# A change to a kernel

A Trainium2 kernel in raw Bass for eight cores. Each change is traced through the code before it is run; then its result is given, and at the end why.

## The inputs

From the reference program:

~~~python
kernel_name = 'mk_seq_postln_d1_jaxref_1024_450b25'
~~~

The reference program's inputs, by name, type and shape, before any split over the cores:

~~~text
L0_attn_input_tensor: float32 [8, 4096, 1024]
L0_attn_ln_gamma: float32 [1024]
L0_attn_ln_beta: float32 [1024]
L0_attn_W_in: float32 [1024, 4232]
L0_attn_b_in: float32 [4232]
L0_attn_A_log: float32 [8]
L0_attn_D_skip: float32 [8]
L0_attn_dt_bias: float32 [8]
L0_attn_W_out: float32 [2048, 1024]
L0_attn_b_out: float32 [1024]
L0_ffn_U1: float32 [1024, 256]
L0_ffn_V1: float32 [256, 4096]
L0_ffn_b1: float32 [4096]
L0_ffn_U2: float32 [4096, 256]
L0_ffn_V2: float32 [256, 1024]
L0_ffn_b2: float32 [1024]
~~~

## The kernel

This version passes the check below. Parts that the changes do not touch are left out, as marked.

~~~python
import numpy as np
from contextlib import ExitStack
import concourse.bass as bass
import concourse.mybir as mybir
from concourse.bass import AP
from concourse.bass_utils import run_bass_kernel_spmd
F32 = mybir.dt.float32
I32 = mybir.dt.int32
AF = mybir.ActivationFunctionType
ALU = mybir.AluOpType
D = 1024
SEQ = 4096
HEADS = 8
T = 512
NT = SEQ // T
NC = 4
EPS = 1e-5
RING = 6
WZ, WX, WO, WU2, WU1, WV1, WV2, WP = 0, 16, 32, 48, 56, 58, 66, 68
TZ, TX, TO = WZ, WX, WO
TP = 48
PAIR = {1: 4, 2: 5, 3: 3, 4: 0, 5: 1, 6: 6, 7: 2}
RAW = {1: 0, 2: 2, 6: 3}
COMB = {4: 0, 5: 1, 7: 2, 3: 3}
def build_nc():
    nc = bass.Bass("TRN2", target_bir_lowering=False)
    ctx = ExitStack()
    def din(name, shape):
        return nc.dram_tensor(name, shape, F32, kind="ExternalInput")
    dx = din("x", [SEQ, D])
    dxf = din("xf", [8, 128, SEQ])
    dw = din("wst", [84, 128, 1024])
# ... lines 33 to 50 left out
    dout = nc.dram_tensor("out", [SEQ, D], F32, kind="ExternalOutput")
    dscr = nc.dram_tensor("scr", [2, 8, T], F32, kind="Internal")
    dwt = nc.dram_tensor("wt", [64, 128, 1024], F32, kind="Internal")
    def sb(name, *shape):
        return ctx.enter_context(nc.sbuf_tensor(name, list(shape), F32))
# ... lines 56 to 59 left out
    xs = [sb("xs0", 128, NC, 512), sb("xs1", 128, NC, 512)]
    M = [sb("M0", 128, 2, 2, 384), sb("M1", 128, 2, 2, 384)]
    W = sb("W", 128, 2, 384)
    abc = sb("abc", 128, 2, T)
    S = sb("S", 128, 4608)
    MV = [sb("MV0", 128, T), sb("MV1", 128, T)]
# ... lines 66 to 68 left out
    ring = sb("ring", 128, RING, 1024)
    wbc = sb("wbcS", 128, 8, 128)
    wdt = sb("wdtS", 128, 8, 8)
    PT = sb("PT", 128, 2, T)
    Hs = sb("Hs", 128, 4, T)
# ... lines 74 to 85 left out
    b1 = sb("b1S", 128, 32)
# ... lines 87 to 105 left out
    hp = [S[:, 3072 + i * 768:3072 + (i + 1) * 768].rearrange("p (a b) -> p a b", a=3) for i in range(2)]
    tw = [S[:, i * 2048:(i + 1) * 2048].rearrange("p (a b) -> p a b", a=4) for i in range(2)]
    tw += [uT[1][:, i * 4:(i + 1) * 4, :] for i in range(2)]
    Wf = xst[1]
    Rb, Mb = xst[0][:, 0:512], xst[0][:, 512:1024]
    QT = PT
    PS = ctx.enter_context(nc.psum_tensor("PS", [128, 4096], F32))
    def ps(bank, n=512, off=0, p0=0, pn=128):
        return PS[p0:p0 + pn, bank * 512 + off:bank * 512 + off + n]
    def sem(name):
        return ctx.enter_context(nc.semaphore(name))
    pe_lnb, pe_dt, pe_bc, pe_z, pe_atm, pe_btm, pe_g = (
        sem(n) for n in ("pe_lnb", "pe_dt", "pe_bc", "pe_z", "pe_atm", "pe_btm", "pe_g"))
    pe_t, pe_p, pe_h, pe_q, pe_f, pe_xs, pe_y, pe_hinc, pe_o = (
        sem(n) for n in ("pe_t", "pe_p", "pe_h", "pe_q", "pe_f", "pe_xs", "pe_y", "pe_hinc", "pe_o"))
    pe_zp, pe_xp, pe_op, pe_xw = (sem(n) for n in ("pe_zp", "pe_xp", "pe_op", "pe_xw"))
    v_u = sem("v_u")
    v_pro, v_st, v_dg, v_na, v_bc, v_a, v_stk, v_gb = (
        sem(n) for n in ("v_pro", "v_st", "v_dg", "v_na", "v_bc", "v_a", "v_stk", "v_gb"))
    v_x1T, v_e, v_mv, v_m, v_qt, v_xs, v_f, v_out, v_g, v_h, v_o, v_x1 = (
        sem(n) for n in ("v_x1T", "v_e", "v_mv", "v_m", "v_qt", "v_xs", "v_f", "v_out", "v_g", "v_h",
                         "v_o", "v_x1"))
    v_zc, v_xp, v_op, v_s3, v_sy, v_su, v_hp = (
        sem(n) for n in ("v_zc", "v_xp", "v_op", "v_s3", "v_sy", "v_su", "v_hp"))
    s_pro, s_l, s_w, s_z, s_e, s_mv, s_p, s_gelu, s_rm, s_uT, s_zc = (
        sem(n) for n in ("s_pro", "s_l", "s_w", "s_z", "s_e", "s_mv", "s_p", "s_gelu", "s_rm", "s_uT", "s_zc"))
    g_bw, g_b2, g_tw = (sem(n) for n in ("g_bw", "g_b2", "g_tw"))
    d_res, d_out, d_scr, d_r, d_xf, d_abc = (
        sem(n) for n in ("d_res", "d_out", "d_scr", "d_r", "d_xf", "d_abc"))
    d_xst = [sem("d_xst%d" % i) for i in range(2)]
    d_tl, d_ts = ([sem("%s%d" % (n, i)) for i in range(4)] for n in ("d_tl", "d_ts"))
    d_w = [sem("d_w%d" % i) for i in range(RING)]
    d_late, d_xf0 = sem("d_late"), sem("d_xf0")
    d_row = [sem("d_row%d" % i) for i in range(NC)]
    n_res, n_late = 12, 6
    d_ts_all = [16 * (6 + 4)] * 4
    def zbase(j, q):
        return 28 * (j - 1) + 7 * q
    def xbase(j, g):
        return 14 * (j - 1) + 7 * g
    def z_weights(j, q, ns):
        return [((dw, WZ + 4 * q + RAW[n]) if n in RAW else (dwt, TZ + 4 * q + COMB[n]), pe_zp, zbase(j, q) + n)
                for n in ns]
    def o_weights(j, q, ns):
        return [((dw, WO + 4 * q + RAW[n]) if n in RAW else (dwt, TO + 4 * q + COMB[n]), pe_op, zbase(j, q) + n)
                for n in ns]
    def x_weights(j, g, ns):
        out = []
        for n in ns:
            for h in range(2):
                if n in RAW:
                    place = (dw, WX + 8 * g + 4 * h + RAW[n])
                else:
                    place = (dwt, TX + 8 * g + 4 * h + COMB[n])
                out.append((place, pe_xp, xbase(j, g) + n))
        return out
    first, rest = (1, 2, 3, 4), (5, 6, 7)
    stream = []
# ... lines 164 to 172 left out
    for j in range(1, NT + 1):
        if j < NT:
            stream += z_weights(j, 0, first + rest)
        stream += [((dw, WU1 + i), pe_p, 2 * j) for i in range(2)]
        for p in range(16):
            if p % 2 == 0:
                stream += [((dw, WV1 + p // 2), pe_h, 32 * (j - 1) + 2 * p + 4)]
            if p:
                stream += [((None, p - 1), pe_q, 16 * (j - 1) + p)]
        stream += [((None, 15), pe_q, 16 * j)]
        if j < NT:
            stream += x_weights(j, 0, (1,))
        stream += [((dw, WV2 + i), pe_f, 4 * j) for i in range(2)]
# ... lines 186 to 188 left out
            stream += x_weights(j, 1, first + rest) + o_weights(j, 1, first + rest)
            stream += z_weights(j, 3, first + rest)
            stream += o_weights(j, 2, first + rest) + o_weights(j, 3, first + rest)
    landings, landed = [0] * RING, []
    for n, ((tensor, _), _, _) in enumerate(stream):
        landings[n % RING] += 16 if tensor else 32
        landed.append(landings[n % RING])
    def sync_program(e):
        for dst, src in (
            (ident[:], dident.ap()), (ones[:], dones.ap()), (gam[:], dgam.ap()), (bet[:], dbet.ap()),
            (wdt[:], dwdt.ap()), (wbc[:], dwbc.ap()), (bdt[:], dbdt.ap()), (dtb[:], ddtb.ap()),
            (Acol[:], dalog.ap()), (bBs[:], dbB.ap()), (bCs[64:128], dbC.ap()), (bz[:], dbz.ap()),
        ):
            e.dma_start(out=dst, in_=src).then_inc(d_res, 16)
        for n, ((tensor, place), _, _) in enumerate(stream):
            if n == n_first:
                for i in range(4):
                    e.wait_ge(d_ts[i], d_ts_all[i])
            if n == RING:
                for dst, src in (
                    (mask[:], dmask.ap()), (Dbc[:], AP(ddsk, 0, [[0, 128], [1, 8]])),
                    (bxb[:], AP(dbx, 0, [[0, 128], [1, 2048]])), (bob[:], AP(dbo, 0, [[0, 128], [1, 1024]])),
                    (b2b[:], AP(db2, 0, [[0, 128], [1, 1024]])), (b1[:], db1.ap()),
                ):
                    e.dma_start(out=dst, in_=src).then_inc(d_late, 16)
            if n >= RING:
                _, done, count = stream[n - RING]
                e.wait_ge(done, count)
            if tensor is None:
                e.dma_start(out=ring[:, n % RING, 0:512],
                            in_=AP(dwt, (TP + place) * 131072, [[1024, 128], [1, 512]])).then_inc(d_w[n % RING], 16)
                e.dma_start(out=ring[:, n % RING, 512:896],
                            in_=AP(dw, (WP + place) * 131072, [[1024, 128], [1, 384]])).then_inc(d_w[n % RING], 16)
                continue
            e.dma_start(out=ring[:, n % RING], in_=AP(tensor, place * 131072, [[1024, 128], [1, 1024]])).then_inc(
                d_w[n % RING], 16)
        e.wait_ge(d_out, 16 * NC * NT)
    def tensor_program(e):
        taken = 0
        def slot():
            nonlocal taken
            n = taken
            taken += 1
            e.wait_ge(d_w[n % RING], landed[n])
            return ring[:, n % RING]
        def ln_broadcast(j):
# ... lines 235 to 273 left out
        def operand(n, a, combined, k, half):
            if n in (1, 2):
                return a[:, k + half * (n - 1), 0:256]
            if n in (5, 7):
                return a[:, k + (half if n == 7 else 0), 256:512]
            return combined[{4: 0, 3: 1, 6: 2}[n]][:, k, :]
# ... lines 280 to 364 left out
        def ffn(j):
# ... lines 366 to 379 left out
            for mt in range(2):
# ... lines 381 to 383 left out
                    mm = e.matmul(ps(4 + mt), w[k // 4][:, o:o + 128], x1T[:, k, :], start=(k == 0), stop=(k == 7))
                mm.then_inc(pe_p, 1)
            e.wait_ge(s_p, 2 * j + 2)
            w1, w2 = {}, {}
            def hidden(m):
                if m % 4 == 0:
                    w1[m // 4] = slot()
                if m >= 4:
                    e.wait_ge(s_gelu, 32 * j + m - 3)
                for k in range(2):
                    o = (m % 4) * 256 + k * 128
                    mm = e.matmul(ps(m % 4), w1[m // 4][:, o:o + 128], PT[:, k, :], start=(k == 0), stop=(k == 1))
                mm.then_inc(pe_h, 1)
            def second(p):
                w = slot()
                e.wait_ge(v_hp, 16 * j + p + 1)
                for n in (1, 2, 7, 3, 4, 5, 6):
                    o = PAIR[n] * 128
                    mm = e.matmul(ps(4 + (n - 1) // 2, 256, (n - 1) % 2 * 256), w[:, o:o + 128],
                                  operand(n, Hs[:, 2 * (p % 2):2 * (p % 2) + 2], hp[p % 2], 0, 1)
                                  if n in (1, 2, 5, 7) else hp[p % 2][:, {4: 0, 3: 1, 6: 2}[n], :],
                                  start=(p == 0 and n in (1, 3, 5, 7)), stop=(p == 15), skip_group_check=True)
                mm.then_inc(pe_q, 1)
            hidden(0)
            hidden(1)
            for p in range(1, 16):
                hidden(2 * p)
                hidden(2 * p + 1)
                second(p - 1)
            second(15)
        def ffn_out(j):
            w = [slot(), slot()]
            e.wait_ge(v_qt, j + 1)
            for c in range(NC):
                if c >= 2:
                    e.wait_ge(v_f, 4 * j + c - 1)
                for n2 in range(2):
                    for k2 in range(2):
                        mm = e.matmul(ps(4 + 2 * (c % 2) + n2), QT[:, k2, c * 128:(c + 1) * 128],
                                      w[k2][:, n2 * 512:(n2 + 1) * 512], start=(k2 == 0), stop=(k2 == 1))
                mm.then_inc(pe_f, 1)
# ... lines 425 to 569 left out
    def vector_program(e):
# ... lines 571 to 586 left out
        def ln_rows(c, done):
            e.drain()
            for i in range(2):
                for h in range(2):
                    e.bn_stats(bst[:, c + i, h, :], r[:, c + i, h * 512:(h + 1) * 512])
            e.drain()
            for i in range(2):
                e.bn_aggr(mv[:, c + i, :], bst[:, c + i, :, :].rearrange("p a b -> p (a b)"))
            rsqrt(slice(c, c + 2))
            for i in range(c, c + 2):
                e.tensor_scalar(r[:, i, :], r[:, i, :], mv[:, i, 0:1], rs[:, i:i + 1],
                                ALU.subtract, ALU.mult).then_inc(done, 1)
        def row_stats(j, c):
            if j:
                e.wait_ge(d_xst[c % 2], 16 * (2 * (j - 1) + c // 2 + 1))
                rows = xst[c % 2][:]
            else:
                e.wait_ge(d_row[c], 16)
                rows = r[:, c, :]
            for i in range(2):
                st = e.bn_stats(bst[:, c, i, :], rows[:, i * 512:(i + 1) * 512])
            if j:
                st.then_inc(v_st, 1)
        def row_scales(j):
            e.drain()
            for c in range(NC):
                e.bn_aggr(mv[:, c, :], bst[:, c, :, :].rearrange("p a b -> p (a b)"))
            rsqrt(slice(0, NC))
            e.scalar_tensor_tensor(nm[:], mv[:, :, 0], -1.0, rs[:], ALU.mult, ALU.mult)
            e.drain()
        def row_diagonals(j):
            if j == 0:
                e.wait_ge(d_res, 16 * n_res)
            e.drain()
            for c in range(NC):
                e.tensor_scalar_mul(Wf[:, c * 128:(c + 1) * 128], ident[:], rs[:, c:c + 1])
            for c in range(NC):
                dg = e.tensor_scalar_mul(Wf[:, 512 + c * 128:512 + (c + 1) * 128], ident[:], nm[:, c:c + 1])
            dg.then_inc(v_dg, 1)
        def ln1(j):
            for c in range(NC):
                row_stats(j, c)
            row_scales(j)
            row_diagonals(j)
# ... lines 631 to 662 left out
        def columns(j):
            if j == 0:
                e.wait_ge(d_late, 16 * n_late)
            e.wait_ge(pe_btm, j + 1)
            if j:
                e.wait_ge(g_bw, 4 * j)
            e.tensor_copy(Btm[:], ps(4, 256).rearrange("p (a b) -> p a b", a=NC))
            e.wait_ge(pe_g, j + 1)
            e.tensor_tensor(Gm[:, 0, :], ps(7, 384), mask[:], ALU.mult)
            e.tensor_tensor(Gm[:, 1, :], ps(5, 384), mask[:], ALU.mult)
            e.wait_ge(pe_atm, j + 1)
            e.tensor_copy(atm[:], ps(6, 384).rearrange("p (a b) -> p a b", a=NC))
            e.drain().then_inc(v_gb, 1)
        def differences(j, q):
            n = 4 * j + q
            m = M[q % 2]
            e.wait_ge(d_abc, 16 * (n + 1))
            if n >= 2:
                e.wait_ge(pe_y, 2 * n - 2)
            for b in range(2):
                for hh in range(2):
                    h, t0 = 2 * q + hh, b * 256
                    e.tensor_scalar(m[:, b, hh, 0:256], abc[:, hh, t0:t0 + 256],
                                    atm[:, 2 * b, 32 + h:33 + h], 0.0, ALU.subtract, ALU.min)
                    dif = e.tensor_scalar(m[:, b, hh, 256:384], abc[:, hh, t0 + 128:t0 + 256],
                                          atm[:, 2 * b + 1, 32 + h:33 + h], 0.0, ALU.subtract, ALU.min)
            dif.then_inc(v_e, 1)
        def masks(j, q, b):
            n = 4 * j + q
            m = M[q % 2]
            e.drain()
            for hh in range(2):
                h = 2 * q + hh
                e.tensor_scalar_mul(W[:, hh, 0:256], Gm[:, b, 0:256], atm[:, 2 * b, h:h + 1])
                e.tensor_scalar_mul(W[:, hh, 256:384], Gm[:, b, 256:384], atm[:, 2 * b + 1, h:h + 1])
            e.drain()
            if b == 0:
                e.wait_ge(s_e, n + 1)
            e.tensor_tensor(m[:, b], m[:, b], W[:], ALU.mult)
            e.drain()
            for hh in range(2):
                h = 2 * q + hh
                for o in (0, 256):
                    dd = e.scalar_tensor_tensor(m[:, b, hh, o:o + 128], ident[:], Dbc[:, h:h + 1],
                                                m[:, b, hh, o:o + 128], ALU.mult, ALU.add)
            dd.then_inc(v_m, 1)
        def carries(j, q):
            e.wait_ge(s_mv, 4 * j + q + 1)
            e.tensor_copy(el[q % 2][:], MV[q % 2][:, 255:512:256])
            e.drain()
            e.tensor_tensor(MV[q % 2][:], MV[q % 2][:], C2[:], ALU.mult).then_inc(v_mv, 1)
        def all_masks(j, q):
            differences(j, q)
            carries(j, q)
            masks(j, q, 0)
            masks(j, q, 1)
# ... lines 719 to 743 left out
        def x_sum(j, g, n):
            e.wait_ge(pe_xp, xbase(j, g) + n)
            bank = 0 if n in (1, 3, 5, 7) else 2
            p = PS[:, bank * 512:(bank + 2) * 512].rearrange("p (a b) -> p a b", a=2)
            fh, c = {1: (0, 0), 2: (0, 0), 3: (1, 0), 4: (1, 2), 5: (1, 2), 6: (1, 0), 7: (0, 2)}[n]
            dst = xs[fh][:, c:c + 2, :]
            if n in (1, 3, 4, 7):
                bias = bxb[:, (2 * g + fh) * 512:(2 * g + fh + 1) * 512]
                for i in range(2):
                    ev = e.tensor_tensor(dst[:, i, :], p[:, i, :], bias, ALU.add)
            else:
                e.drain()
                ev = e.tensor_tensor(dst, p, dst, ALU.add)
            ev.then_inc(v_xp, 1)
# ... lines 758 to 779 left out
        def scaled(j, i):
            u = uT[j % 2][:, 2 * i:2 * i + 2, :]
            e.tensor_tensor(u, u, Rb.unsqueeze(1).broadcast_to([128, 2, 512]), ALU.mult)
            e.drain()
            e.tensor_tensor(u, u, Mb.unsqueeze(1).broadcast_to([128, 2, 512]), ALU.add).then_inc(v_u, 1)
# ... lines 785 to 806 left out
        def o_out(j, q, c):
            e.wait_ge(pe_o, 16 * j + 4 * q + c + 1)
            e.tensor_tensor(r[:, c, :], PS[:, 2 * (c % 2) * 512:2 * (c % 2) * 512 + 1024], r[:, c, :],
                            ALU.add).then_inc(v_o, 1)
        def ffn_sum(j, c):
            e.wait_ge(pe_f, 4 * j + c + 1)
            e.wait_ge(g_b2, 4 * j + c + 1)
            b0 = 2048 + 1024 * (c % 2)
            e.drain()
            e.tensor_tensor(r[:, c, :], PS[:, b0:b0 + 1024], r[:, c, :], ALU.add).then_inc(v_f, 1)
        def x1_copies(j):
            for f in range(8):
                e.wait_ge(pe_t, 8 * j + f + 1)
                e.tensor_copy(uT[j % 2][:, f, :], ps(f % 4)).then_inc(v_x1T, 1)
        def hidden_parts(j, p):
            h, o = Hs[:, 2 * (p % 2):2 * (p % 2) + 2], hp[p % 2]
            a11, a12, a21, a22 = h[:, 0, 0:256], h[:, 1, 0:256], h[:, 0, 256:512], h[:, 1, 256:512]
            e.wait_ge(s_gelu, 32 * j + 2 * p + 2)
            if 16 * j + p >= 2:
                e.wait_ge(pe_q, 16 * j + p - 1)
            e.tensor_tensor(o[:, 0], a21, a22, ALU.add)
            e.drain()
            e.tensor_tensor(o[:, 1], o[:, 0], a11, ALU.subtract)
            e.tensor_tensor(a21, a11, a21, ALU.subtract)
            e.drain()
            e.tensor_tensor(o[:, 2], a12, o[:, 1], ALU.subtract).then_inc(v_hp, 1)
        def q_copies(j):
            e.wait_ge(pe_q, 16 * (j + 1))
            def p(n):
                return ps(4 + (n - 1) // 2, 256, (n - 1) % 2 * 256)
            q11, q12, q21, q22 = QT[:, 0, 0:256], QT[:, 1, 0:256], QT[:, 0, 256:512], QT[:, 1, 256:512]
            e.tensor_copy(q11, p(1))
            e.drain()
            e.tensor_tensor(q12, p(3), q11, ALU.add)
            e.drain()
            e.tensor_tensor(q22, p(5), q12, ALU.add)
            e.tensor_tensor(q11, p(2), q11, ALU.add)
            e.drain()
            e.tensor_tensor(q21, p(7), q22, ALU.add)
            e.tensor_tensor(q12, p(4), q12, ALU.add)
            e.drain()
            e.tensor_tensor(q22, p(4), q22, ALU.add)
            e.tensor_tensor(q12, p(6), q12, ALU.add)
            e.drain().then_inc(v_qt, 1)
# ... lines 851 to 918 left out
        for j in range(1, NT):
# ... lines 920 to 923 left out
            columns(j)
            x1_copies(j - 1)
            differences(j, 0)
            hidden_parts(j - 1, 0)
            carries(j, 0)
            hidden_parts(j - 1, 1)
            masks(j, 0, 0)
            hidden_parts(j - 1, 2)
            masks(j, 0, 1)
            hidden_parts(j - 1, 3)
            differences(j, 1)
            for i in range(4):
                hidden_parts(j - 1, 4 + i)
                if j + 1 < NT:
                    row_stats(j + 1, i)
            hidden_parts(j - 1, 8)
            if j + 1 < NT:
                row_scales(j + 1)
            hidden_parts(j - 1, 9)
            if j + 1 < NT:
                row_diagonals(j + 1)
            for p in range(10, 16):
                hidden_parts(j - 1, p)
            q_copies(j - 1)
            x_sum(j, 0, 1)
            ffn_sum(j - 1, 0)
# ... lines 950 to 1027 left out
        j = NT - 1
        ln_rows(2, v_x1)
        x1_copies(j)
        for p in range(16):
            hidden_parts(j, p)
        q_copies(j)
        ffn_sum(j, 0)
        ffn_sum(j, 1)
# ... lines 1036 to 1039 left out
    def scalar_program(e):
        def ln_copies(j):
            e.wait_ge(pe_lnb, j + 1)
            e.activation(Rb, ps(6), AF.Identity)
            e.activation(Mb, ps(7), AF.Identity).then_inc(s_rm, 1)
        def affine(j):
            for f in range(8):
                e.wait_ge(v_u, 4 * j + f // 2 + 1)
                e.activation(uT[j % 2][:, f, :], uT[j % 2][:, f, :], AF.Identity, scale=gam[:, f:f + 1],
                             bias=bet[:, f:f + 1]).then_inc(s_uT, 1)
        def silu(q):
            for i in range(4):
                ft = 4 * q + i
                e.wait_ge(pe_z, ft + 1)
                e.activation(sz[q % 2][:, i, :], ps(i % 2), AF.Silu, bias=bz[:, ft:ft + 1]).then_inc(s_z, 1)
# ... lines 1055 to 1080 left out
        def softplus(j):
            e.wait_ge(v_na, j + 1)
            e.activation(dtl, dtn, AF.Exp)
            e.drain()
            e.activation(dtl, dtl, AF.Ln, bias=ones[64:72, 0:1]).then_inc(s_l, 1)
        def step_weights(j):
            e.wait_ge(v_a, j + 1)
            for b in range(2):
                bs = slice(b * 256, (b + 1) * 256)
                wx = e.activation(wT[:, bs], aT[:, bs], AF.Exp, scale=-1.0, bias=aT[:, b * 256 + 255:b * 256 + 256])
            wx.then_inc(s_w, 1)
        def hidden(j):
            for mt in range(2):
                e.wait_ge(pe_p, 2 * j + mt + 1)
                e.activation(PT[:, mt, :], ps(4 + mt), AF.Identity).then_inc(s_p, 1)
            for m in range(32):
                n = 32 * j + m
                e.wait_ge(pe_h, n + 1)
                if n >= 4:
                    e.wait_ge(pe_q, n // 2 - 1)
                e.activation(Hs[:, m % 4], ps(m % 4), AF.Gelu_apprx_tanh, bias=b1[:, m:m + 1]).then_inc(s_gelu, 1)
        e.dma_start(out=uT[0][:], in_=AP(dxf, 0, [[SEQ, 128], [128 * SEQ, 8], [1, T]])).then_inc(d_xf0, 16)
        e.wait_ge(d_res, 16 * n_res)
        e.activation(Acol[:], Acol[:], AF.Exp).then_inc(s_pro, 1)
        ln_copies(0)
        affine(0)
# ... lines 1107 to 1144 left out
    def gpsimd_program(e):
# ... lines 1146 to 1155 left out
        def load_features(j):
            if j >= 2:
                e.wait_ge(pe_p, 2 * (j - 1))
            else:
                for i in range(2, 4):
                    e.wait_ge(d_ts[i], d_ts_all[i])
            e.dma_start(out=uT[j % 2][:], in_=AP(dxf, j * T, [[SEQ, 128], [128 * SEQ, 8], [1, T]])).then_inc(d_xf, 16)
# ... lines 1163 to 1169 left out
        def weighted_b(j, q):
            n = 4 * j + q
            if q == 0:
                e.wait_ge(v_gb, j + 1)
            if n >= 2:
                e.wait_ge(pe_hinc, 2 * n - 2)
            for c in range(NC):
                for hh in range(2):
                    h = 64 + 2 * q + hh
                    bw = e.tensor_scalar(Bw[q % 2][:, c, hh, :], Btm[:, c, :], atm[:, c, h:h + 1], None, ALU.mult)
            bw.then_inc(g_bw, 1)
        def parts(i):
            place = 4 * (i // 2) * 131072 + i % 2 * 512
            raw = AP(dw, place, [[1024, 128], [131072, 4], [1, 512]])
            if i < 24:
                return raw, [AP(dwt, place, [[1024, 128], [131072, 4], [1, 512]])]
            return raw, [AP(dwt, (TP + 4 * (i - 24)) * 131072 + c * 128, [[1024, 128], [131072, 4], [1, 128]])
                         for c in range(4)]
        def load_part(i):
            if i >= 4:
                e.wait_ge(d_ts[i % 4], 16 * (i // 4))
            e.dma_start(out=tw[i % 4], in_=parts(i)[0]).then_inc(d_tl[i % 4], 16)
        def combine(i):
            t = tw[i % 4]
            if i + 2 < 28:
                load_part(i + 2)
            e.wait_ge(d_tl[i % 4], 16 * (i // 4 + 1))
            e.tensor_tensor(t[:, 0], t[:, 1], t[:, 0], ALU.subtract)
            e.tensor_tensor(t[:, 1], t[:, 3], t[:, 1], ALU.subtract).then_inc(g_tw, 1)
            e.wait_ge(g_tw, 3 * i + 1)
            e.tensor_tensor(t[:, 3], t[:, 3], t[:, 0], ALU.subtract).then_inc(g_tw, 1)
            e.wait_ge(g_tw, 3 * i + 2)
            e.tensor_tensor(t[:, 2], t[:, 2], t[:, 3], ALU.subtract).then_inc(g_tw, 1)
            e.wait_ge(g_tw, 3 * i + 3)
            stores = parts(i)[1]
            for c, out in enumerate(stores):
                src = t if len(stores) == 1 else t[:, c].rearrange("p (a b) -> p a b", a=4)
                e.dma_start(out=out, in_=src).then_inc(d_ts[i % 4], 16)
        def spread_first(j):
            e.wait_ge(v_a, j + 1)
            e.dma_start(out=dscr.ap()[j % 2], in_=aT[:]).then_inc(d_scr, 16)
            e.wait_ge(d_scr, 16 * (j + 1))
            spread(j, 0)
        def store(j):
            for c in range(NC):
                e.wait_ge(v_out, 4 * j + c + 1)
                e.dma_start(out=AP(dout, (j * T + c * 128) * D, [[D, 128], [1, D]]), in_=r[:, c, :]).then_inc(d_out, 16)
        def load_residual(j):
            e.wait_ge(d_out, 16 * NC * j)
            e.dma_start(out=r[:], in_=AP(dx, j * T * D, [[D, 128], [128 * D, NC], [1, D]])).then_inc(d_r, 16)
        def add_b2(j):
            e.wait_ge(pe_t, 8 * (j + 1))
            for c in range(NC):
                e.tensor_tensor(r[:, c, :], r[:, c, :], b2b[:], ALU.add).then_inc(g_b2, 1)
# ... lines 1224 to 1243 left out
            combine(i)
        load_features(1)
        weighted_b(0, 3)
        for j in range(1, NT):
            spread_first(j)
            weighted_b(j, 0)
            spread(j, 1)
# ... lines 1251 to 1272 left out
def _prep_shared(L0_attn_W_in, L0_attn_b_in, L0_attn_A_log, L0_attn_D_skip,
# ... lines 1274 to 1280 left out
    wz = W[:, 0:2048].reshape(2, 4, 128, 4, 2, 256).transpose(3, 0, 4, 2, 1, 5).reshape(16, 128, 1024)
    wx = W[:, 2048:4096].reshape(2, 2, 2, 128, 2, 2, 512).transpose(4, 1, 0, 5, 3, 2, 6).reshape(16, 128, 1024)
    wo = f(L0_attn_W_out).reshape(4, 2, 2, 128, 2, 512).transpose(0, 1, 4, 3, 2, 5).reshape(16, 128, 1024)
    u1 = f(L0_ffn_U1).reshape(2, 4, 128, 256).transpose(0, 2, 1, 3).reshape(2, 128, 1024)
    v1 = f(L0_ffn_V1).reshape(2, 128, 8, 4, 128).transpose(2, 1, 3, 0, 4).reshape(8, 128, 1024)
    u2 = f(L0_ffn_U2).reshape(2, 8, 2, 128, 2, 128).transpose(0, 2, 4, 3, 1, 5).reshape(8, 128, 1024)
    up = f(L0_ffn_U2).reshape(16, 2, 128, 2, 128)
    wp = np.zeros((16, 128, 1024), np.float32)
    for i, (kh, fh) in enumerate(((0, 0), (1, 0), (1, 1))):
        wp[:, :, i * 128:(i + 1) * 128] = up[:, kh, :, fh, :]
    v2 = f(L0_ffn_V2).reshape(2, 128, 1024)
    m["wst"] = c(np.concatenate([wz, wx, wo, u2, u1, v1, v2, wp], axis=0))
    m["wbc"] = c(W[:, 4096:4224].reshape(8, 128, 128).transpose(1, 0, 2))
    m["wdt"] = c(W[:, 4224:4232].reshape(8, 128, 8).transpose(1, 0, 2))
    m["bz"] = c(b[0:2048].reshape(16, 128).T)
# ... lines 1296 to 1333 left out
~~~

## The check

Each version is built for the chip and then run in the instruction-level simulator with its race detector on. The run must end, and the outputs must be finite and agree with the reference within bounds. A version can fail by a data race, a semaphore race, a deadlock, NaN or inf, wrong values, a read of memory that it has not written, or a refusal by the build. The simulator fills memory that was never written with NaN and refuses most reads of bytes that still belong to an earlier tile.

## Change 1, to the kernel above

~~~diff
--- before.py
+++ after.py
@@ -16,10 +16,14 @@
 NC = 4
 EPS = 1e-5
 RING = 6
-WZ, WX, WO, WU2, WU1, WV1, WV2, WP = 0, 16, 32, 48, 56, 58, 66, 68
+WZ, WX, WO, WU2, WV1, WU1, WV2, WP, WH = 0, 16, 32, 48, 56, 64, 66, 68, 76
 TZ, TX, TO = WZ, WX, WO
-TP = 48
-PAIR = {1: 4, 2: 5, 3: 3, 4: 0, 5: 1, 6: 6, 7: 2}
+TP, TH = 48, 56
+H_ORDER = ((1, 4, 3), (2, 5, 6, 7))
+H_AT = {1: 0, 4: 256, 3: 512, 2: 0, 6: 256, 5: 512, 7: 768}
+U_ORDER = ((1, 2, 7), (3, 4, 5, 6))
+U_AT = {1: 0, 2: 256, 7: 512, 6: 0, 4: 256, 5: 512, 3: 768}
+H_FIRST = (3, 1, 0, 2)
 RAW = {1: 0, 2: 2, 6: 3}
 COMB = {4: 0, 5: 1, 7: 2, 3: 3}
 def build_nc():
@@ -109,6 +113,8 @@
     Wf = xst[1]
     Rb, Mb = xst[0][:, 0:512], xst[0][:, 512:1024]
     QT = PT
+    hb = [Hs, xs[0]]
+    sp = [xs[1][:, 0, 0:256], xs[1][:, 0, 256:512], xs[1][:, 1, 0:256], xs[1][:, 1, 256:512]]
     PS = ctx.enter_context(nc.psum_tensor("PS", [128, 4096], F32))
     def ps(bank, n=512, off=0, p0=0, pn=128):
         return PS[p0:p0 + pn, bank * 512 + off:bank * 512 + off + n]
@@ -118,17 +124,18 @@
         sem(n) for n in ("pe_lnb", "pe_dt", "pe_bc", "pe_z", "pe_atm", "pe_btm", "pe_g"))
     pe_t, pe_p, pe_h, pe_q, pe_f, pe_xs, pe_y, pe_hinc, pe_o = (
         sem(n) for n in ("pe_t", "pe_p", "pe_h", "pe_q", "pe_f", "pe_xs", "pe_y", "pe_hinc", "pe_o"))
-    pe_zp, pe_xp, pe_op, pe_xw = (sem(n) for n in ("pe_zp", "pe_xp", "pe_op", "pe_xw"))
+    pe_zp, pe_xp, pe_op, pe_xw, pe_hp = (sem(n) for n in ("pe_zp", "pe_xp", "pe_op", "pe_xw", "pe_hp"))
     v_u = sem("v_u")
     v_pro, v_st, v_dg, v_na, v_bc, v_a, v_stk, v_gb = (
         sem(n) for n in ("v_pro", "v_st", "v_dg", "v_na", "v_bc", "v_a", "v_stk", "v_gb"))
     v_x1T, v_e, v_mv, v_m, v_qt, v_xs, v_f, v_out, v_g, v_h, v_o, v_x1 = (
         sem(n) for n in ("v_x1T", "v_e", "v_mv", "v_m", "v_qt", "v_xs", "v_f", "v_out", "v_g", "v_h",
                          "v_o", "v_x1"))
-    v_zc, v_xp, v_op, v_s3, v_sy, v_su, v_hp = (
-        sem(n) for n in ("v_zc", "v_xp", "v_op", "v_s3", "v_sy", "v_su", "v_hp"))
-    s_pro, s_l, s_w, s_z, s_e, s_mv, s_p, s_gelu, s_rm, s_uT, s_zc = (
-        sem(n) for n in ("s_pro", "s_l", "s_w", "s_z", "s_e", "s_mv", "s_p", "s_gelu", "s_rm", "s_uT", "s_zc"))
+    v_zc, v_xp, v_op, v_s3, v_sy, v_su, v_hp, v_hc, v_sp = (
+        sem(n) for n in ("v_zc", "v_xp", "v_op", "v_s3", "v_sy", "v_su", "v_hp", "v_hc", "v_sp"))
+    s_pro, s_l, s_w, s_z, s_e, s_mv, s_p, s_gelu, s_rm, s_uT, s_zc, s_hc = (
+        sem(n) for n in ("s_pro", "s_l", "s_w", "s_z", "s_e", "s_mv", "s_p", "s_gelu", "s_rm", "s_uT", "s_zc",
+                         "s_hc"))
     g_bw, g_b2, g_tw = (sem(n) for n in ("g_bw", "g_b2", "g_tw"))
     d_res, d_out, d_scr, d_r, d_xf, d_abc = (
         sem(n) for n in ("d_res", "d_out", "d_scr", "d_r", "d_xf", "d_abc"))
@@ -138,11 +145,19 @@
     d_late, d_xf0 = sem("d_late"), sem("d_xf0")
     d_row = [sem("d_row%d" % i) for i in range(NC)]
     n_res, n_late = 12, 6
-    d_ts_all = [16 * (6 + 4)] * 4
+    part_buffer = [i % 4 if i < 28 else i % 2 for i in range(32)]
+    stores_of = [1 if i < 24 else 2 for i in range(32)]
+    loads_to = [16 * part_buffer[:i + 1].count(part_buffer[i]) for i in range(32)]
+    stores_before = [16 * sum(stores_of[k] for k in range(i) if part_buffer[k] == part_buffer[i]) for i in range(32)]
+    d_ts_all = [16 * sum(stores_of[k] for k in range(32) if part_buffer[k] == b) for b in range(4)]
     def zbase(j, q):
         return 28 * (j - 1) + 7 * q
     def xbase(j, g):
         return 14 * (j - 1) + 7 * g
+    def hbase(j, d):
+        return 49 * j + 7 * (d - 1)
+    def hsums(j, d):
+        return 21 * j + 3 * (d - 1)
     def z_weights(j, q, ns):
         return [((dw, WZ + 4 * q + RAW[n]) if n in RAW else (dwt, TZ + 4 * q + COMB[n]), pe_zp, zbase(j, q) + n)
                 for n in ns]
@@ -174,12 +189,12 @@
         if j < NT:
             stream += z_weights(j, 0, first + rest)
         stream += [((dw, WU1 + i), pe_p, 2 * j) for i in range(2)]
-        for p in range(16):
-            if p % 2 == 0:
-                stream += [((dw, WV1 + p // 2), pe_h, 32 * (j - 1) + 2 * p + 4)]
-            if p:
-                stream += [((None, p - 1), pe_q, 16 * (j - 1) + p)]
-        stream += [((None, 15), pe_q, 16 * j)]
+        stream += [(("first", 0), pe_h, 4 * j)]
+        for d in range(1, 9):
+            for i in range(2):
+                if d < 8:
+                    stream += [(("hidden", (d, i)), pe_hp, hbase(j - 1, d) + (3, 7)[i])]
+                stream += [(("second", (d - 1, i)), pe_q, 16 * (j - 1) + 2 * d - 1 + i)]
         if j < NT:
             stream += x_weights(j, 0, (1,))
         stream += [((dw, WV2 + i), pe_f, 4 * j) for i in range(2)]
@@ -189,9 +204,27 @@
             stream += x_weights(j, 1, first + rest) + o_weights(j, 1, first + rest)
             stream += z_weights(j, 3, first + rest)
             stream += o_weights(j, 2, first + rest) + o_weights(j, 3, first + rest)
+    def pieces(kind, place):
+        def src(tensor, where, column, dims):
+            return AP(tensor, where * 131072 + column, [[1024, 128]] + dims)
+        if kind == "first":
+            return [(0, 4, 256, src(dw, WV1, 0, [[131072, 4], [1, 256]]))]
+        if kind == "hidden":
+            d, i = place
+            if i == 0:
+                return [(0, 1, 256, src(dw, WH + d, 0, [[1, 256]])),
+                        (256, 2, 256, src(dwt, TH + d, 0, [[768, 2], [1, 256]]))]
+            return [(0, 1, 512, src(dw, WH + d, 256, [[1, 512]])), (512, 1, 512, src(dwt, TH + d, 256, [[1, 512]]))]
+        if kind == "second":
+            d, i = place
+            if i == 0:
+                return [(0, 1, 512, src(dw, WP + d, 0, [[1, 512]])), (512, 1, 256, src(dwt, TP + d, 512, [[1, 256]]))]
+            return [(0, 1, 256, src(dw, WP + d, 512, [[1, 256]])), (256, 1, 512, src(dwt, TP + d, 0, [[1, 512]])),
+                    (768, 1, 256, src(dwt, TP + d, 768, [[1, 256]]))]
+        return [(0, 1, 1024, src(kind, place, 0, [[1, 1024]]))]
     landings, landed = [0] * RING, []
-    for n, ((tensor, _), _, _) in enumerate(stream):
-        landings[n % RING] += 16 if tensor else 32
+    for n, ((kind, place), _, _) in enumerate(stream):
+        landings[n % RING] += 16 * len(pieces(kind, place))
         landed.append(landings[n % RING])
     def sync_program(e):
         for dst, src in (
@@ -200,7 +233,7 @@
             (Acol[:], dalog.ap()), (bBs[:], dbB.ap()), (bCs[64:128], dbC.ap()), (bz[:], dbz.ap()),
         ):
             e.dma_start(out=dst, in_=src).then_inc(d_res, 16)
-        for n, ((tensor, place), _, _) in enumerate(stream):
+        for n, ((kind, place), _, _) in enumerate(stream):
             if n == n_first:
                 for i in range(4):
                     e.wait_ge(d_ts[i], d_ts_all[i])
@@ -214,14 +247,11 @@
             if n >= RING:
                 _, done, count = stream[n - RING]
                 e.wait_ge(done, count)
-            if tensor is None:
-                e.dma_start(out=ring[:, n % RING, 0:512],
-                            in_=AP(dwt, (TP + place) * 131072, [[1024, 128], [1, 512]])).then_inc(d_w[n % RING], 16)
-                e.dma_start(out=ring[:, n % RING, 512:896],
-                            in_=AP(dw, (WP + place) * 131072, [[1024, 128], [1, 384]])).then_inc(d_w[n % RING], 16)
-                continue
-            e.dma_start(out=ring[:, n % RING], in_=AP(tensor, place * 131072, [[1024, 128], [1, 1024]])).then_inc(
-                d_w[n % RING], 16)
+            for column, count, width, src in pieces(kind, place):
+                dst = ring[:, n % RING, column:column + count * width]
+                if count > 1:
+                    dst = dst.rearrange("p (a b) -> p a b", a=count)
+                e.dma_start(out=dst, in_=src).then_inc(d_w[n % RING], 16)
         e.wait_ge(d_out, 16 * NC * NT)
     def tensor_program(e):
         taken = 0
@@ -384,33 +414,75 @@
                     mm = e.matmul(ps(4 + mt), w[k // 4][:, o:o + 128], x1T[:, k, :], start=(k == 0), stop=(k == 7))
                 mm.then_inc(pe_p, 1)
             e.wait_ge(s_p, 2 * j + 2)
-            w1, w2 = {}, {}
-            def hidden(m):
-                if m % 4 == 0:
-                    w1[m // 4] = slot()
-                if m >= 4:
-                    e.wait_ge(s_gelu, 32 * j + m - 3)
+            w = slot()
+            for m in range(4):
                 for k in range(2):
-                    o = (m % 4) * 256 + k * 128
-                    mm = e.matmul(ps(m % 4), w1[m // 4][:, o:o + 128], PT[:, k, :], start=(k == 0), stop=(k == 1))
+                    o = (2 * k + m % 2) * 256 + m // 2 * 128
+                    mm = e.matmul(ps(H_FIRST[m]), w[:, o:o + 128], PT[:, k, :], start=(k == 0), stop=(k == 1))
                 mm.then_inc(pe_h, 1)
-            def second(p):
+            inputs = {1: PT[:, 0, 0:256], 2: PT[:, 1, 0:256], 7: PT[:, 1, 256:512], 4: sp[0], 3: sp[1], 6: sp[2],
+                      5: sp[3]}
+            def hidden(d, n, w):
+                a, x2, x = 3 * d % 4, (3 * d + 1) % 4, (3 * d + 2) % 4
+                if n == 1:
+                    if d >= 3:
+                        e.wait_ge(v_hc, hsums(j, d - 2) + 3)
+                    elif d == 2:
+                        e.wait_ge(s_gelu, 16 * j + 2)
+                    else:
+                        e.wait_ge(s_gelu, 16 * j + 1)
+                elif n == 4:
+                    if d >= 2:
+                        e.wait_ge(v_hc, hsums(j, d - 1) + 1)
+                    else:
+                        e.wait_ge(v_sp, j + 1)
+                else:
+                    done, count = {3: (s_hc, hsums(j, d) + 1), 2: (s_gelu, 16 * j + 2 * d), 5: (s_hc, hsums(j, d) + 3),
+                                   6: (s_hc, hsums(j, d) + 2), 7: (v_hc, hsums(j, d) + 2)}[n]
+                    e.wait_ge(done, count)
+                bank = {2: x2, 4: x, 6: x}[n] if n in (2, 4, 6) else a
+                for i in range(2):
+                    o = H_AT[n] + i * 128
+                    mm = e.matmul(ps(bank, 256, i * 256), w[:, o:o + 128], inputs[n],
+                                  start=(n in (1, 2, 4) and i == 0), stop=True, skip_group_check=True)
+                mm.then_inc(pe_hp, 1)
+            def second(d, part, lo, hi, w):
+                order = U_ORDER[part]
+                for x in range(lo, hi):
+                    i, n = x // len(order), order[x % len(order)]
+                    p = 2 * d + i
+                    if part == 0 and x == 0:
+                        e.wait_ge(s_gelu, 16 * j + 2 * d + (1 if d else 2))
+                    elif part == 1 and n == 3:
+                        e.wait_ge(v_hp, 16 * j + p + 1)
+                    h = hb[d % 2][:, 2 * i:2 * i + 2]
+                    o = U_AT[n] + i * 128
+                    mm = e.matmul(ps(4 + (n - 1) // 2, 256, (n - 1) % 2 * 256), w[:, o:o + 128],
+                                  operand(n, h, hp[i], 0, 1) if n in (1, 2, 5, 7)
+                                  else hp[i][:, {4: 0, 3: 1, 6: 2}[n], :],
+                                  start=(p == 0 and n in (1, 3, 5, 7)), stop=(p == 15), skip_group_check=True)
+                if hi == 2 * len(order):
+                    mm.then_inc(pe_q, 1)
+            for d in range(1, 8):
                 w = slot()
-                e.wait_ge(v_hp, 16 * j + p + 1)
-                for n in (1, 2, 7, 3, 4, 5, 6):
-                    o = PAIR[n] * 128
-                    mm = e.matmul(ps(4 + (n - 1) // 2, 256, (n - 1) % 2 * 256), w[:, o:o + 128],
-                                  operand(n, Hs[:, 2 * (p % 2):2 * (p % 2) + 2], hp[p % 2], 0, 1)
-                                  if n in (1, 2, 5, 7) else hp[p % 2][:, {4: 0, 3: 1, 6: 2}[n], :],
-                                  start=(p == 0 and n in (1, 3, 5, 7)), stop=(p == 15), skip_group_check=True)
-                mm.then_inc(pe_q, 1)
-            hidden(0)
-            hidden(1)
-            for p in range(1, 16):
-                hidden(2 * p)
-                hidden(2 * p + 1)
-                second(p - 1)
-            second(15)
+                hidden(d, 1, w)
+                u = slot()
+                second(d - 1, 0, 0, 2, u)
+                hidden(d, 4, w)
+                second(d - 1, 0, 2, 4, u)
+                hidden(d, 3, w)
+                second(d - 1, 0, 4, 6, u)
+                w = slot()
+                hidden(d, 2, w)
+                u = slot()
+                second(d - 1, 1, 0, 2, u)
+                hidden(d, 5, w)
+                second(d - 1, 1, 2, 4, u)
+                hidden(d, 6, w)
+                second(d - 1, 1, 4, 8, u)
+                hidden(d, 7, w)
+            second(7, 0, 0, 6, slot())
+            second(7, 1, 0, 8, slot())
         def ffn_out(j):
             w = [slot(), slot()]
             e.wait_ge(v_qt, j + 1)
@@ -687,14 +759,15 @@
                     dif = e.tensor_scalar(m[:, b, hh, 256:384], abc[:, hh, t0 + 128:t0 + 256],
                                           atm[:, 2 * b + 1, 32 + h:33 + h], 0.0, ALU.subtract, ALU.min)
             dif.then_inc(v_e, 1)
-        def masks(j, q, b):
-            n = 4 * j + q
-            m = M[q % 2]
+        def mask_weights(j, q, b):
             e.drain()
             for hh in range(2):
                 h = 2 * q + hh
                 e.tensor_scalar_mul(W[:, hh, 0:256], Gm[:, b, 0:256], atm[:, 2 * b, h:h + 1])
                 e.tensor_scalar_mul(W[:, hh, 256:384], Gm[:, b, 256:384], atm[:, 2 * b + 1, h:h + 1])
+        def mask_ends(j, q, b):
+            n = 4 * j + q
+            m = M[q % 2]
             e.drain()
             if b == 0:
                 e.wait_ge(s_e, n + 1)
@@ -706,6 +779,9 @@
                     dd = e.scalar_tensor_tensor(m[:, b, hh, o:o + 128], ident[:], Dbc[:, h:h + 1],
                                                 m[:, b, hh, o:o + 128], ALU.mult, ALU.add)
             dd.then_inc(v_m, 1)
+        def masks(j, q, b):
+            mask_weights(j, q, b)
+            mask_ends(j, q, b)
         def carries(j, q):
             e.wait_ge(s_mv, 4 * j + q + 1)
             e.tensor_copy(el[q % 2][:], MV[q % 2][:, 255:512:256])
@@ -818,18 +894,36 @@
             for f in range(8):
                 e.wait_ge(pe_t, 8 * j + f + 1)
                 e.tensor_copy(uT[j % 2][:, f, :], ps(f % 4)).then_inc(v_x1T, 1)
-        def hidden_parts(j, p):
-            h, o = Hs[:, 2 * (p % 2):2 * (p % 2) + 2], hp[p % 2]
-            a11, a12, a21, a22 = h[:, 0, 0:256], h[:, 1, 0:256], h[:, 0, 256:512], h[:, 1, 256:512]
-            e.wait_ge(s_gelu, 32 * j + 2 * p + 2)
-            if 16 * j + p >= 2:
-                e.wait_ge(pe_q, 16 * j + p - 1)
-            e.tensor_tensor(o[:, 0], a21, a22, ALU.add)
-            e.drain()
-            e.tensor_tensor(o[:, 1], o[:, 0], a11, ALU.subtract)
-            e.tensor_tensor(a21, a11, a21, ALU.subtract)
-            e.drain()
-            e.tensor_tensor(o[:, 2], a12, o[:, 1], ALU.subtract).then_inc(v_hp, 1)
+        def input_parts(j):
+            a11, a12, a21, a22 = PT[:, 0, 0:256], PT[:, 1, 0:256], PT[:, 0, 256:512], PT[:, 1, 256:512]
+            e.wait_ge(s_p, 2 * j + 2)
+            e.tensor_tensor(sp[0], a21, a22, ALU.add)
+            e.tensor_tensor(sp[3], a11, a21, ALU.subtract)
+            e.drain()
+            e.tensor_tensor(sp[1], sp[0], a11, ALU.subtract)
+            e.drain()
+            e.tensor_tensor(sp[2], a12, sp[1], ALU.subtract).then_inc(v_sp, 1)
+        def hidden_sums(j, d):
+            h = hb[d % 2].rearrange("p (i f) t -> p f i t", f=2)
+            a, x2, x = 3 * d % 4, (3 * d + 1) % 4, (3 * d + 2) % 4
+            for n, bank, at, put, dst in ((2, x2, 4, 1, h[:, 0, :, 0:256]), (5, a, 5, 2, h[:, 1, :, 256:512]),
+                                          (6, x, 6, 3, h[:, 1, :, 0:256])):
+                e.wait_ge(pe_hp, hbase(j, d) + at)
+                e.wait_ge(s_hc, hsums(j, d) + put)
+                e.tensor_tensor(dst, ps(bank).rearrange("p (a b) -> p a b", a=2), dst, ALU.add).then_inc(v_hc, 1)
+        def hidden_parts(j, d):
+            e.wait_ge(s_gelu, 16 * j + 2 * d + 2)
+            if 8 * j + d:
+                e.wait_ge(pe_q, 16 * j + 2 * d)
+            for i in range(2):
+                h, o = hb[d % 2][:, 2 * i:2 * i + 2], hp[i]
+                a11, a12, a21, a22 = h[:, 0, 0:256], h[:, 1, 0:256], h[:, 0, 256:512], h[:, 1, 256:512]
+                e.tensor_tensor(o[:, 0], a21, a22, ALU.add)
+                e.drain()
+                e.tensor_tensor(o[:, 1], o[:, 0], a11, ALU.subtract)
+                e.tensor_tensor(a21, a11, a21, ALU.subtract)
+                e.drain()
+                e.tensor_tensor(o[:, 2], a12, o[:, 1], ALU.subtract).then_inc(v_hp, 1)
         def q_copies(j):
             e.wait_ge(pe_q, 16 * (j + 1))
             def p(n):
@@ -924,26 +1018,40 @@
             columns(j)
             x1_copies(j - 1)
             differences(j, 0)
+            input_parts(j - 1)
             hidden_parts(j - 1, 0)
             carries(j, 0)
+            hidden_sums(j - 1, 1)
+            mask_weights(j, 0, 0)
             hidden_parts(j - 1, 1)
-            masks(j, 0, 0)
+            mask_ends(j, 0, 0)
+            hidden_sums(j - 1, 2)
+            mask_weights(j, 0, 1)
             hidden_parts(j - 1, 2)
-            masks(j, 0, 1)
+            mask_ends(j, 0, 1)
+            hidden_sums(j - 1, 3)
+            differences(j, 1)
             hidden_parts(j - 1, 3)
-            differences(j, 1)
-            for i in range(4):
-                hidden_parts(j - 1, 4 + i)
-                if j + 1 < NT:
-                    row_stats(j + 1, i)
-            hidden_parts(j - 1, 8)
+            if j + 1 < NT:
+                row_stats(j + 1, 0)
+            hidden_sums(j - 1, 4)
+            if j + 1 < NT:
+                row_stats(j + 1, 1)
+            hidden_parts(j - 1, 4)
+            hidden_sums(j - 1, 5)
+            if j + 1 < NT:
+                row_stats(j + 1, 2)
+            hidden_parts(j - 1, 5)
+            if j + 1 < NT:
+                row_stats(j + 1, 3)
+            hidden_sums(j - 1, 6)
             if j + 1 < NT:
                 row_scales(j + 1)
-            hidden_parts(j - 1, 9)
+            hidden_parts(j - 1, 6)
             if j + 1 < NT:
                 row_diagonals(j + 1)
-            for p in range(10, 16):
-                hidden_parts(j - 1, p)
+            hidden_sums(j - 1, 7)
+            hidden_parts(j - 1, 7)
             q_copies(j - 1)
             x_sum(j, 0, 1)
             ffn_sum(j - 1, 0)
@@ -1028,8 +1136,11 @@
         j = NT - 1
         ln_rows(2, v_x1)
         x1_copies(j)
-        for p in range(16):
-            hidden_parts(j, p)
+        input_parts(j)
+        hidden_parts(j, 0)
+        for d in range(1, 8):
+            hidden_sums(j, d)
+            hidden_parts(j, d)
         q_copies(j)
         ffn_sum(j, 0)
         ffn_sum(j, 1)
@@ -1093,12 +1204,35 @@
             for mt in range(2):
                 e.wait_ge(pe_p, 2 * j + mt + 1)
                 e.activation(PT[:, mt, :], ps(4 + mt), AF.Identity).then_inc(s_p, 1)
-            for m in range(32):
-                n = 32 * j + m
-                e.wait_ge(pe_h, n + 1)
-                if n >= 4:
-                    e.wait_ge(pe_q, n // 2 - 1)
-                e.activation(Hs[:, m % 4], ps(m % 4), AF.Gelu_apprx_tanh, bias=b1[:, m:m + 1]).then_inc(s_gelu, 1)
+            for m in range(4):
+                e.wait_ge(pe_h, 4 * j + m + 1)
+                g = e.activation(Hs[:, m], ps(H_FIRST[m]), AF.Gelu_apprx_tanh, bias=b1[:, m:m + 1])
+                if m >= 2:
+                    g.then_inc(s_gelu, 1)
+            for d in range(1, 8):
+                h = hb[d % 2]
+                quarter = h.rearrange("p (i f) t -> p f i t", f=2)
+                a, x = 3 * d % 4, (3 * d + 2) % 4
+                if d >= 2:
+                    e.wait_ge(pe_q, 16 * j + 2 * d - 2)
+                for i, (bank, dst) in enumerate(((a, quarter[:, 0, :, 0:256]), (x, quarter[:, 1, :, 256:512]),
+                                                 (a, quarter[:, 1, :, 0:256]))):
+                    e.wait_ge(pe_hp, hbase(j, d) + i + 1)
+                    e.activation(dst, ps(bank).rearrange("p (a b) -> p a b", a=2), AF.Identity).then_inc(s_hc, 1)
+                e.wait_ge(v_hc, hsums(j, d) + 1)
+                for i in range(2):
+                    m = 4 * d + 2 * i
+                    e.activation(h[:, 2 * i, 0:256], h[:, 2 * i, 0:256], AF.Gelu_apprx_tanh, bias=b1[:, m:m + 1])
+                e.wait_ge(v_hc, hsums(j, d) + 3)
+                for i in range(2):
+                    m = 4 * d + 2 * i + 1
+                    g = e.activation(h[:, 2 * i + 1], h[:, 2 * i + 1], AF.Gelu_apprx_tanh, bias=b1[:, m:m + 1])
+                g.then_inc(s_gelu, 1)
+                e.wait_ge(pe_hp, hbase(j, d) + 7)
+                for i in range(2):
+                    m = 4 * d + 2 * i
+                    g = e.activation(h[:, 2 * i, 256:512], ps(a, 256, i * 256), AF.Gelu_apprx_tanh, bias=b1[:, m:m + 1])
+                g.then_inc(s_gelu, 1)
         e.dma_start(out=uT[0][:], in_=AP(dxf, 0, [[SEQ, 128], [128 * SEQ, 8], [1, T]])).then_inc(d_xf0, 16)
         e.wait_ge(d_res, 16 * n_res)
         e.activation(Acol[:], Acol[:], AF.Exp).then_inc(s_pro, 1)
@@ -1183,17 +1317,19 @@
             raw = AP(dw, place, [[1024, 128], [131072, 4], [1, 512]])
             if i < 24:
                 return raw, [AP(dwt, place, [[1024, 128], [131072, 4], [1, 512]])]
-            return raw, [AP(dwt, (TP + 4 * (i - 24)) * 131072 + c * 128, [[1024, 128], [131072, 4], [1, 128]])
-                         for c in range(4)]
+            return raw, [AP(dwt, (TP + 2 * (i - 24) + c) * 131072, [[1024, 128], [256, 4], [1, 256]])
+                         for c in range(2)]
         def load_part(i):
-            if i >= 4:
-                e.wait_ge(d_ts[i % 4], 16 * (i // 4))
-            e.dma_start(out=tw[i % 4], in_=parts(i)[0]).then_inc(d_tl[i % 4], 16)
+            b = part_buffer[i]
+            if stores_before[i]:
+                e.wait_ge(d_ts[b], stores_before[i])
+            e.dma_start(out=tw[b], in_=parts(i)[0]).then_inc(d_tl[b], 16)
         def combine(i):
-            t = tw[i % 4]
-            if i + 2 < 28:
+            b = part_buffer[i]
+            t = tw[b]
+            if i + 2 < 32:
                 load_part(i + 2)
-            e.wait_ge(d_tl[i % 4], 16 * (i // 4 + 1))
+            e.wait_ge(d_tl[b], loads_to[i])
             e.tensor_tensor(t[:, 0], t[:, 1], t[:, 0], ALU.subtract)
             e.tensor_tensor(t[:, 1], t[:, 3], t[:, 1], ALU.subtract).then_inc(g_tw, 1)
             e.wait_ge(g_tw, 3 * i + 1)
@@ -1203,8 +1339,8 @@
             e.wait_ge(g_tw, 3 * i + 3)
             stores = parts(i)[1]
             for c, out in enumerate(stores):
-                src = t if len(stores) == 1 else t[:, c].rearrange("p (a b) -> p a b", a=4)
-                e.dma_start(out=out, in_=src).then_inc(d_ts[i % 4], 16)
+                src = t if len(stores) == 1 else t[:, :, c * 256:(c + 1) * 256]
+                e.dma_start(out=out, in_=src).then_inc(d_ts[b], 16)
         def spread_first(j):
             e.wait_ge(v_a, j + 1)
             e.dma_start(out=dscr.ap()[j % 2], in_=aT[:]).then_inc(d_scr, 16)
@@ -1244,6 +1380,8 @@
             combine(i)
         load_features(1)
         weighted_b(0, 3)
+        for i in range(28, 32):
+            combine(i)
         for j in range(1, NT):
             spread_first(j)
             weighted_b(j, 0)
@@ -1282,14 +1420,16 @@
     wx = W[:, 2048:4096].reshape(2, 2, 2, 128, 2, 2, 512).transpose(4, 1, 0, 5, 3, 2, 6).reshape(16, 128, 1024)
     wo = f(L0_attn_W_out).reshape(4, 2, 2, 128, 2, 512).transpose(0, 1, 4, 3, 2, 5).reshape(16, 128, 1024)
     u1 = f(L0_ffn_U1).reshape(2, 4, 128, 256).transpose(0, 2, 1, 3).reshape(2, 128, 1024)
-    v1 = f(L0_ffn_V1).reshape(2, 128, 8, 4, 128).transpose(2, 1, 3, 0, 4).reshape(8, 128, 1024)
+    v1 = f(L0_ffn_V1).reshape(2, 128, 2, 8, 2, 128).transpose(2, 0, 4, 1, 3, 5).reshape(8, 128, 1024)
     u2 = f(L0_ffn_U2).reshape(2, 8, 2, 128, 2, 128).transpose(0, 2, 4, 3, 1, 5).reshape(8, 128, 1024)
-    up = f(L0_ffn_U2).reshape(16, 2, 128, 2, 128)
-    wp = np.zeros((16, 128, 1024), np.float32)
+    up = f(L0_ffn_U2).reshape(8, 2, 2, 128, 2, 128).transpose(2, 4, 0, 3, 1, 5)
+    vp = f(L0_ffn_V1).reshape(2, 128, 8, 2, 2, 128).transpose(0, 4, 2, 1, 3, 5)
+    wp, wh = np.zeros((8, 128, 1024), np.float32), np.zeros((8, 128, 1024), np.float32)
     for i, (kh, fh) in enumerate(((0, 0), (1, 0), (1, 1))):
-        wp[:, :, i * 128:(i + 1) * 128] = up[:, kh, :, fh, :]
+        wp[:, :, i * 256:(i + 1) * 256] = up[kh, fh].reshape(8, 128, 256)
+        wh[:, :, i * 256:(i + 1) * 256] = vp[kh, fh].reshape(8, 128, 256)
     v2 = f(L0_ffn_V2).reshape(2, 128, 1024)
-    m["wst"] = c(np.concatenate([wz, wx, wo, u2, u1, v1, v2, wp], axis=0))
+    m["wst"] = c(np.concatenate([wz, wx, wo, u2, v1, u1, v2, wp, wh], axis=0))
     m["wbc"] = c(W[:, 4096:4224].reshape(8, 128, 128).transpose(1, 0, 2))
     m["wdt"] = c(W[:, 4224:4232].reshape(8, 128, 8).transpose(1, 0, 2))
     m["bz"] = c(b[0:2048].reshape(16, 128).T)
~~~

### Trace

1. Hunks in the diff's order.
 - Constants: `WV1` becomes 56, `WU1` 64, `WH` 76 is new. `TP, TH = 48, 56`. New tables `H_AT`, `U_AT`, `H_FIRST`.
 - `hb = [Hs, xs[0]]`, and `sp` is four 256-wide pieces of `xs[1]`.
 - New semaphores `pe_hp`, `v_hc`, `v_sp`, `s_hc`.
 - `part_buffer`, `stores_of`, `loads_to`, `stores_before`, `d_ts_all` are lists over 32 parts.
 - The stream gains kinds "first", "hidden", "second", and `pieces` gives their DMAs into `ring`.
 - The tensor `ffn` gets a Winograd hidden product in banks 0 to 3 and `second` in two parts in banks 4 to 7.
 - Vector: `masks` is split; `input_parts` and `hidden_sums` are new; `hidden_parts` goes by pairs; loop order changes.
 - Scalar `hidden`: copies and gelus by quarters.
 - Host: `v1`, `wp`, `wh` are repacked.

2. Do the places fit? `wst` holds 16+16+16+8+8+2+2+8+8 = 84 planes, equal to the declared 84, in the order of the constants. `dwt` has 64 planes; `TP` takes 48 to 55 and `TH` 56 to 63. For i = 24, `TP + 2 * (i - 24) + c` gives 48 and 49; for i = 31 it gives 62 and 63. In bounds.

3. Do the columns agree? `combine` leaves t0 as product 4, t1 as 5, t2 as 7, t3 as 3 (`COMB`). The "hidden" piece 0 loads raw 1 at 0, then the step-768 pair t0, t3 at 256 and 512: `H_AT` 4:256, 3:512. Piece 1 puts raw 2 and 6 at 0 and 256, and t1, t2 at 512 and 768: `H_AT` 5, 7. "second" piece 0 gives 1, 2, 7 at 0, 256, 512; piece 1 gives 6, 4, 5, 3 at 0, 256, 512, 768. `U_AT` says the same.

4. Is the hidden arithmetic right? Bank a gathers 1, then 3, 5, 7; bank x gathers 4, 6; bank x2 holds 2. The sums are 1+2, 1+3+4+6, 1+3+5+4 and 1+3+5+7, the same four as `q_copies`. The first matmul into each bank has start only for i == 0; the Trainium skill's PSUM page says the cleared bits cover the whole bank, so the i == 1 half overwrites once and then accumulates. Sound.

5. Are banks reused too early? a = 3d, x2 = 3d+1, x = 3d+2 mod 4, so x2(d) = a(d-1), x(d) = x2(d-1), a(d) = x(d-2). Product 2 waits `s_gelu` at 16j+2d, which is the final gelu of d-1 (2 + 2(d-1) increments). Product 4 waits `v_hc` of d-1 plus 1, product 1 waits `v_hc` of d-2 plus 3. For d = 1: bank 3 held m = 0, and `s_gelu` 16j+1 comes with m = 2, later on the same FIFO. Last trip d = 7: banks 1, 2, 3, same rule. Closed.

6. Ring order: `ffn` takes hidden(d,0), second(d-1,0), hidden(d,1), second(d-1,1), as the stream lists them; releases are +3, 2d-1, +7, 2d. They match the increments.

7. The `hp` buffers: `hidden_parts(j, d)` waits `pe_q` at 16j+2d, both parts of d-1. `hb[d % 2]` is rewritten after `pe_q` 16j+2d-2, both parts of d-2. Closed by those waits. Some `xs` accesses (xs_out, ssm) are left out, so the borrowing of `xs` is checked only against the printed accesses.

8. Now the gpsimd side. `part_buffer = [i % 4 if i < 28 else i % 2 ...]`: parts 24 to 31 get buffers 0, 1, 2, 3, 0, 1, 0, 1. `combine(i)` prefetches with `load_part(i + 2)` before its own stores. For i below 26 the part i+2 lies in another buffer (mod 4). combine(26) calls load_part(28): buffer 0, `stores_before[28]` = 16 * (6 + 2) = 128, parts 0, 4, ..., 20 and 24. All those stores were issued earlier, so the wait can be met. combine(27) calls load_part(29): buffer 1, also 128, part 25 being stored. It can be met.

9. combine(28): is the prefetched part still in another buffer? b = part_buffer[28] = 0, and load_part(30) has part_buffer[30] = 0. The two share a buffer. load_part(30) executes
 `e.wait_ge(d_ts[b], stores_before[i])`
 with stores_before[30] = 16 * (six parts at 1 store, part 24 at 2, part 28 at 2) = 16 * 10 = 160.

10. Who raises `d_ts[0]` from 128 to 160? Only the `then_inc(d_ts[b], 16)` on the stores of part 28. These stand at the end of combine(28), after `load_part(i + 2)` in the same gpsimd program. Could they have been issued elsewhere? Each `combine` is the sole issuer of its stores in the printed code, and part 28 is stored only by the added loop `for i in range(28, 32): combine(i)`. The wait is in gpsimd's own stream ahead of the stores it waits for. `d_ts[0]` stays at 128.

11. Could the count be off by a store, so that 128 suffices? Each part from 24 on returns `for c in range(2)`, two stores, and `stores_of` gives 2. The old constant 16 * (6 + 4) was six plus one part of four stores; the new 24 gives two, so 128 is exact before part 28. The wait for 160 therefore cannot be met.

12. What hangs behind it? gpsimd never reaches `spread_first(1)`, `store` or the later loop, and `d_ts_all[0]` = 160 is never met, so the sync program stops at `n == n_first` (where n_first stands is left out). `d_out` then never reaches 16 * NC * NT. It does not depend on timing.

13. Is anything met earlier? Operand shapes in the new code are 128-partition fp32 and the GpSimd operations touch SBUF only; no build refusal is seen. Parts 28 and 29 are loaded into `S` after the stores of 24 and 25, so no race there. S readers in u_part are left out; they do not alter the stall.

14. Weighing: the arithmetic, banks and ring close. The self-wait in combine(28) is certain on every schedule: gpsimd waits for stores that it issues only after the wait. The forecast is a deadlock.

Verdict before the run: it deadlocks (chance of passing: 3 in 100).

### Result

The version deadlocked.

~~~text
DeadlockException: Deadlock detected!
simulate(): machine quiescent with 5 timeline(s) still parked — deadlock:
  Core 0: PL waits for an instruction of its own.
  Core 0: PL is stuck at I-21063 (EventSemaphore, just before kernel.py:1326): d_ts0 (Sem178) is 128 and must be >= 160. PL I-21073 (DMACopy, kernel.py:1343) would add 16, but comes 10 instructions after this wait, on the same engine; 3 more instructions would add to it.
  Core 0: DVE is stuck at I-10323 (EventSemaphore, just before kernel.py:870): d_ts0 (Sem178) is 128 and must be >= 192. PL I-21073 (DMACopy, kernel.py:1343) would add 16, but comes 10 instructions after I-21063, where PL is stuck; 3 more instructions would add to it.
  Core 0: SP is stuck at I-18639 (EventSemaphore, just after kernel.py:254): d_ts0 (Sem178) is 128 and must be >= 192. PL I-21073 (DMACopy, kernel.py:1343) would add 16, but comes 10 instructions after I-21063, where PL is stuck; 3 more instructions would add to it.
  Core 0: PE is stuck at I-737 (EventSemaphore, just before kernel.py:566): v_o (Sem140) is 12 and must be >= 13. DVE I-10332 (TensorTensor, kernel.py:885) would add 1, but comes 9 instructions after I-10323, where DVE is stuck; 3 more instructions would add to it.
  Core 0: ACT is stuck at I-16822 (EventSemaphore, just before kernel.py:1194): v_na (Sem125) is 1 and must be >= 2. DVE I-10383 (TensorScalarPtr, kernel.py:711) would add 1, but comes 60 instructions after I-10323, where DVE is stuck; 6 more instructions would add to it.
~~~

## Trying a fix

Steps 9 to 11 hold: PL's wait I-21063 for d_ts0 >= 160 is in load_part(30), and I-21073, a store of part 28, follows it. DVE and SP wait for the full 192, parts 28 and 30 included; PE and ACT wait behind DVE.

~~~diff
--- before.py
+++ after.py
@@ -1328,5 +1328,5 @@
             b = part_buffer[i]
             t = tw[b]
-            if i + 2 < 32:
+            if i + 2 < 32 and part_buffer[i + 2] != b:
                 load_part(i + 2)
             e.wait_ge(d_tl[b], loads_to[i])
@@ -1342,4 +1342,6 @@
                 src = t if len(stores) == 1 else t[:, :, c * 256:(c + 1) * 256]
                 e.dma_start(out=out, in_=src).then_inc(d_ts[b], 16)
+            if i + 2 < 32 and part_buffer[i + 2] == b:
+                load_part(i + 2)
         def spread_first(j):
             e.wait_ge(v_a, j + 1)
~~~

Only parts 28 and 29 share a buffer with part i + 2, so only their prefetches move behind their stores. The waits for 160 can then be met, and the loads cannot overwrite a tile still being stored. Parts 30 and 31 bring d_ts[0] and d_ts[1] to 192, and no count changes. The combines wait for nothing from DVE or SP. The main risk is a fault hidden so far in the new hidden product, which had not yet run, or in left-out readers of xs and S. Chance of passing: 80 in 100.

The patched version passed the check.

The run confirms that the wait for 160 is now met and that no further fault shows in the simulator; the patched version was not run on a chip. The patch cures the fault and keeps the whole change. Part 30 loads into the buffer of part 28 and part 31 into that of part 29, and by the waits on `d_ts` neither load starts before those stores have landed. The two hunks ran only together, so neither is proven alone.

## Why change 1 failed

The rule that decides comes from the code: a wait in one instruction stream cannot be met by an increment issued after it there. Before the change, four buffers rotated with a prefetch distance of two, so a prefetch never met the part in hand. A chip would hang too, as the Trainium skill's page on debugging hangs lists unsatisfiable semaphore waits.

The trace in hindsight. Steps 8 to 11 decided it; their buffer numbers, the 128 and the 160 recount correctly. Step 12 is false in "`d_ts_all[0]` = 160": buffer 0 holds six single-store parts plus 24, 28 and 30 at two stores each, so it is 16 * 12 = 192. Step 1 is also false in counting `d_ts_all` among the lists over 32 parts: it has four entries, one for each buffer. The result settles that no build refusal came first. Steps 7 and 13 rest partly on left-out `xs` and `S` readers. The deadlocked run stopped before the new hidden product; the patched version ran it with the same buffers and passed, and the trace had named no second fault.

To carry over. When a change makes a prefetch use fewer buffers, check for each trip whether the prefetched part shares the current part's buffer. If it does, and the same instruction stream both waits for the current part's stores and issues them, the wait must come after them in that stream.
